# A change to a kernel

A Trainium2 kernel in raw Bass. Each change is traced through the code before it is run; then its result is given, and at the end why.

## The inputs

The reference program's inputs, by name, type and shape:

~~~text
r_gnn_feature: float32 [512, 128]
ids: int32 [512, 33]
tbl_0: float32 [12500, 128]
tbl_1: float32 [1000, 128]
tbl_2: float32 [1000, 128]
tbl_3: float32 [12500, 128]
tbl_4: float32 [1000, 128]
tbl_5: float32 [12500, 128]
tbl_6: float32 [1000, 128]
tbl_7: float32 [1000, 128]
tbl_8: float32 [1250, 128]
tbl_9: float32 [125000, 128]
tbl_10: float32 [1250, 128]
tbl_11: float32 [12500, 128]
tbl_12: float32 [1000, 128]
tbl_13: float32 [1000, 128]
tbl_14: float32 [1000, 128]
tbl_15: float32 [12500, 128]
tbl_16: float32 [12500, 128]
tbl_17: float32 [1000, 128]
tbl_18: float32 [1250, 128]
tbl_19: float32 [1000, 128]
tbl_20: float32 [1250, 128]
tbl_21: float32 [1250, 128]
tbl_22: float32 [1250, 128]
tbl_23: float32 [1250, 128]
tbl_24: float32 [1250, 128]
tbl_25: float32 [12500, 128]
tbl_26: float32 [12500, 128]
tbl_27: float32 [1250, 128]
tbl_28: float32 [1250, 128]
tbl_29: float32 [1250, 128]
tbl_30: float32 [1250, 128]
tbl_31: float32 [1250, 128]
tbl_32: float32 [1000, 128]
W_top1: float32 [384, 512]
b_top1: float32 [512]
W_top2: float32 [512, 256]
b_top2: float32 [256]
W_top3: float32 [256, 1]
L0_rec_attn_W: float32 [128, 128]
L0_rec_attn_b: float32 [128]
~~~

## The kernel

This version passes the check below. Lines that stand in the diff are not repeated here, as marked.

~~~python
from contextlib import ExitStack
import concourse.bass as bass
from concourse import mybir
F32 = mybir.dt.float32
I32 = mybir.dt.int32
ALU = mybir.AluOpType
ACT = mybir.ActivationFunctionType
AX = mybir.AxisListType
P = 128
FIELDS = 33
HOPS = FIELDS // 2
WIDE = FIELDS + HOPS
PAIRS = FIELDS * HOPS
HALF = PAIRS // 2
BATCH = 512
TILES = BATCH // P
QUADS = 4
STEPS = P // QUADS
BAND = FIELDS * WIDE
GROUP = 3
GPB = 3
ROWS = GROUP * GPB
POOLS = P // ROWS
LEFT = P - POOLS * ROWS
POOL_N = POOLS + 1
CHUNK = 4
CHUNKS = FIELDS // CHUNK + 1
BANKF = 512
# ... lines 29 to 35 stand in the diff
def flat(tensor_ap, offset, dims):
    return bass.AP(tensor=tensor_ap.tensor, offset=offset, ap=dims)
def build(nc, gnn, ids, tables, w_top1, b_top1, w_top2, b_top2, w_top3, attn_w, attn_b, out):
    fields_dram = nc.dram_tensor("fields_scratch", (BATCH * FIELDS, P), F32, kind="Internal").ap()
    band_dram = nc.dram_tensor("band_scratch", (P, BAND), F32, kind="Internal").ap()
    with ExitStack() as ctx:
        def sb(name, shape, dtype=F32):
            return ctx.enter_context(nc.sbuf_tensor(name, shape, dtype))
        def sem(name):
            return ctx.enter_context(nc.semaphore(name))
        idx = sb("idx", [P, TILES, FIELDS], I32)
        ring = sb("ring", [P, 2 * CHUNK, P])
        e_t = [sb(f"e_t{i}", [P, P, WIDE]) for i in range(2)]
        inner = sb("inner", [P, 2, QUADS, PAIRS])
        fm = sb("fm", [P, 2, QUADS, PAIRS])
        gnn_nat = sb("gnn_nat", [P, TILES, P])
        gnn_t = sb("gnn_t", [P, BATCH])
        attn_w_nat = sb("attn_w_nat", [P, P])
        attn_w_t = sb("attn_w_t", [P, P])
        ident = sb("ident", [P, P])
        gnn_diag = sb("gnn_diag", [P, STEPS, QUADS, 32])
        gnn_col = sb("gnn_col", [P, 2, QUADS, 32])
        neg_max = sb("neg_max", [P, 1])
        exp_sum = sb("exp_sum", [P, 1])
        inv_sum = sb("inv_sum", [P, 1])
        exps = sb("exps", [P, PAIRS])
        attn = sb("attn", [P, PAIRS])
        zeros = sb("zeros", [P, BAND])
# ... lines 64 to 76 stand in the diff
        x_ps = ctx.enter_context(nc.psum_tensor("x_ps", [P, 4, BANKF], F32))
        s_ps = ctx.enter_context(nc.psum_tensor("s_ps", [P, 2, BANKF], F32))
# ... lines 79 to 85 stand in the diff
        bands_zeroed = sem("bands_zeroed")
        setup_turned = sem("setup_turned")
        setup_copied = sem("setup_copied")
        gathered = [sem(f"gathered{i}") for i in range(2)]
        stored = [sem(f"stored{i}") for i in range(2)]
        turned = sem("turned")
        turn_copied = sem("turn_copied")
        diag_ready = sem("diag_ready")
        inner_ready = sem("inner_ready")
        col_ready = sem("col_ready")
        x_ready = sem("x_ready")
        fm_ready = sem("fm_ready")
        scores_done = sem("scores_done")
        max_ready = sem("max_ready")
        exp_done = sem("exp_done")
        inv_ready = sem("inv_ready")
        attn_ready = sem("attn_ready")
        band_stored = sem("band_stored")
        pool_loaded = [sem(f"pool_loaded{i}") for i in range(2)]
        pool_done = sem("pool_done")
        pool_read = sem("pool_read")
        pool_summed = sem("pool_summed")
        mlp_done = sem("mlp_done")
# ... lines 109 to 114 stand in the diff
        pool_per_batch = 16 * (1 + GROUP)
        pool_per_tile = [pool_per_batch * (POOLS // 2) + 16 * (1 + LEFT), pool_per_batch * (POOLS // 2)]
        def gathered_by(t, c):
            if c == CHUNKS - 1:
                return gathered_per_tile[0] * (t + 1)
            return gathered_per_tile[c % 2] * t + 16 * CHUNK * (c // 2 + 1)
        block = ctx.enter_context(nc.Block())
        @block.sync
        def _(sp):
# ... lines 124 to 131 stand in the diff
                    flat(fields_dram, t * P * FIELDS * P + c * (CHUNK * P), [[FIELDS * P, P], [1, width * P]]),
                    ring[:, half * CHUNK:half * CHUNK + width, :].rearrange("p f d -> p (f d)"),
                ).then_inc(stored[half], 16)
            def store_tile(t):
                with sp.Fori(0, CHUNKS // 2) as i:
                    for half in range(2):
# ... lines 138 to 144 stand in the diff
                             flat(fields_dram, (t * P + row) * (FIELDS * P),
                                  [[P, GROUP * FIELDS], [GROUP * FIELDS * P, GPB], [1, P]])
                             ).then_inc(pool_loaded[slot], 16)
                for r in range(GROUP):
                    sp.dma_start(band[r * FIELDS:(r + 1) * FIELDS, slot, :, r, :],
                                 flat(band_dram, row * BAND + r * BAND,
# ... lines 151 to 174 stand in the diff
                             ).then_inc(pool_loaded[0], 16)
                for r in range(LEFT):
# ... lines 177 to 189 stand in the diff
        @block.gpsimd
        def _(pool):
            pool.memset(ident[:, :], 0.0).then_inc(ident_zero, 1)
            pool.wait_ge(ident_zero, 1)
            pool.affine_select(out=ident[:, :], in_=ident[:, :], compare_op=ALU.not_equal, fill=1.0, base=0,
                               pattern=[[-1, P]], channel_multiplier=1).then_inc(ident_ready, 1)
            pool.wait_ge(ids_loaded, 16)
# ... lines 197 to 203 stand in the diff
                    for j in range(min(CHUNK, FIELDS - CHUNK * c)):
                        field = CHUNK * c + j
                        pool.indirect_dma_start(
                            ring[:, half * CHUNK + j, :], None, tables[field],
                            bass.IndirectOffsetOnAxis(ap=idx[:, t, field:field + 1], axis=0),
                        ).then_inc(gathered[half], 16)
# ... lines 210 to 253 stand in the diff
                pe.matmul(m_ps[:, 0, 0:LEFT * WIDE], rows[0:LEFT * FIELDS, 0, 0, :],
                          band[0:LEFT * FIELDS, 0, 0, 0:LEFT, :].rearrange("p r w -> p (r w)"),
                          start=True, stop=True).then_inc(pool_done, 1)
            def mlp_layer1(t):
# ... lines 258 to 282 stand in the diff
            pe.transpose(m_ps[:, 0, 0:P], attn_w_nat[:, :], ident[:, :]).then_inc(setup_turned, 1)
            for t in range(TILES):
                mm = pe.transpose(m_ps[:, 1, t * P:(t + 1) * P], gnn_nat[:, t, :], ident[:, :])
# ... lines 286 to 292 stand in the diff
                if t > 0:
                    scores(base - 1, 1, stop=True)
                pair_products(base + 1, 1)
# ... lines 296 to 301 stand in the diff
                if t > 0:
                    for s in (POOL_AT, POOL_AT + 1):
                        pair_products(base + s, s % 2)
                        scores(base + s - 1, (s - 1) % 2)
# ... lines 306 to 425 stand in the diff
                dve.tensor_copy(gnn_col[:, slot, :, :],
                                flat(gnn_diag[:, :, :, :], m * (QUADS * 32), [[STEPS * QUADS * 32, P], [32, QUADS], [1, 32]])
                                ).then_inc(col_ready, 1)
            def copy_chunk(t, field, half, width, count, again):
                dve.wait_ge(turned, count)
                src = flat(m_ps[:, :, :], half * BANKF, [[2 * BANKF, P], [1, P], [P, width]])
                e = e_t[t % 2][:, :, :]
                cp = dve.tensor_copy(flat(e, field, [[P * WIDE, P], [WIDE, P], [1, width]]), src)
# ... lines 434 to 491 stand in the diff
                    normalise(t - 1)
# ... lines 493 to 534 stand in the diff
    import numpy as np
    import concourse.bacc as bacc
    from concourse.bass_utils import run_bass_kernel_spmd
    nc = bacc.Bacc("TRN2", target_bir_lowering=False, num_devices=1)
    arrays, ap = {}, {}
    for name in _INS:
        a = np.ascontiguousarray(inputs[name])
        arrays[f"in_{name}"] = a
        ap[name] = nc.dram_tensor(f"in_{name}", a.shape, mybir.dt.from_np(a.dtype), kind="ExternalInput").ap()
    out = nc.dram_tensor("out_y", (BATCH, 1), F32, kind="ExternalOutput").ap()
    build(nc, ap["r_gnn_feature"], ap["ids"], [ap[f"tbl_{f}"] for f in range(FIELDS)], ap["W_top1"], ap["b_top1"],
          ap["W_top2"], ap["b_top2"], ap["W_top3"], ap["L0_rec_attn_W"], ap["L0_rec_attn_b"], out)
    result = run_bass_kernel_spmd(nc, [arrays], core_ids=[0])
    return result.results[0]["out_y"]
~~~

## The check

Each version is built for the chip and then run in the instruction-level simulator with its race detector on. The run must end, and the outputs must be finite and agree with the reference within bounds. A version can fail by a data race, a semaphore race, a deadlock, NaN or inf, wrong values, a read of memory that it has not written, or a refusal by the build. The simulator fills memory that was never written with NaN and refuses most reads of bytes that still belong to an earlier tile.

## Change 1, to the kernel above

~~~diff
--- before.py
+++ after.py
@@ -29,7 +29,15 @@
 SCALE = 100.0
 POOL_AT = 4
 TRANS_AT = 20
-MLP_AT = 29
+MLP1_AT, MLP2_AT = 29, 31
+MLP3_AT = 1
+LAST = TILES - 1
+L_MLP1, L_MLP2, L_MLP3 = 21, 23, 24
+L_POOL_AT = 25
+STAGE_M = (0, 18, 28, STEPS)
+L_BATCHES = (0, 8, 12)
+TAIL_ROW = ROWS * L_BATCHES[2]
+TAIL_GROUPS = (P - TAIL_ROW) // GROUP
 LAG = 2
 H1, H2 = 512, 256
 K1, C1, C2 = 3, H1 // P, H2 // P
@@ -64,13 +72,17 @@
         rows = sb("rows", [GROUP * FIELDS, 2, GPB, P])
         band = sb("band", [GROUP * FIELDS, 2, GPB, GROUP, WIDE])
         pooled = sb("pooled", [P, ROWS * WIDE])
-        attn_out = sb("attn_out", [P, P])
+        tail_rows = sb("tail_rows", [GROUP * FIELDS, TAIL_GROUPS + 1, P])
+        tail_band = sb("tail_band", [GROUP * FIELDS, TAIL_GROUPS + 1, GROUP, WIDE])
+        attn_out = sb("attn_out", [P, 2, P])
         w1 = sb("w1", [P, K1, H1])
         w2 = sb("w2", [P, C1, H2])
         w3 = sb("w3", [P, C2])
         b1 = sb("b1", [P, C1])
         b2 = sb("b2", [P, C2])
         ab = sb("ab", [P, 1])
+        h1_gnn = sb("h1_gnn", [P, C1, BATCH])
+        h1_sum = sb("h1_sum", [P, C1, P])
         h1 = sb("h1", [P, C1, P])
         h2 = sb("h2", [P, C2, P])
         y = sb("y", [1, BATCH])
@@ -79,7 +91,9 @@
         m_ps = ctx.enter_context(nc.psum_tensor("m_ps", [P, 2, BANKF], F32))
         ids_loaded = sem("ids_loaded")
         gnn_loaded = sem("gnn_loaded")
-        weights_loaded = sem("weights_loaded")
+        biases_loaded = sem("biases_loaded")
+        w1_loaded = sem("w1_loaded")
+        w23_loaded = sem("w23_loaded")
         ident_zero = sem("ident_zero")
         ident_ready = sem("ident_ready")
         cleared = sem("cleared")
@@ -109,6 +123,11 @@
         h1_ready = sem("h1_ready")
         h2_ready = sem("h2_ready")
         y_ready = sem("y_ready")
+        gnn_layer_done = sem("gnn_layer_done")
+        gnn_layer_read = sem("gnn_layer_read")
+        h1_summed = sem("h1_summed")
+        tail_rows_loaded = sem("tail_rows_loaded")
+        tail_band_loaded = sem("tail_band_loaded")
         y_stored = sem("y_stored")
         gathered_per_tile = [16 * (FIELDS - CHUNK * (CHUNKS // 2)), 16 * CHUNK * (CHUNKS // 2)]
         stored_per_tile = [16 * (CHUNKS - CHUNKS // 2), 16 * (CHUNKS // 2)]
@@ -124,8 +143,6 @@
             sp.dma_start(idx[:, :, :], ids.rearrange("(t p) f -> p t f", p=P)).then_inc(ids_loaded, 16)
             sp.dma_start(attn_w_nat[:, :], attn_w).then_inc(gnn_loaded, 16)
             sp.dma_start(gnn_nat[:, :, :], gnn.rearrange("(t p) a -> p t a", p=P)).then_inc(gnn_loaded, 16)
-            sp.wait_ge(cleared, 1)
-            sp.dma_start(band_dram, zeros[:, :]).then_inc(bands_zeroed, 16)
             def store_chunk(t, c, half, width, count):
                 sp.wait_ge(gathered[half], count)
                 sp.dma_start(
@@ -138,7 +155,15 @@
                         store_chunk(t, 2 * i + half, half, CHUNK,
                                     gathered_per_tile[half] * t + 16 * CHUNK + 16 * CHUNK * i)
                 store_chunk(t, CHUNKS - 1, 0, 1, gathered_by(t, CHUNKS - 1))
-            def load_pool(t, k, slot, free_at, row):
+            def store_bands(stage, m0, m1):
+                sp.wait_ge(attn_ready, stage + 1)
+                for q in range(QUADS):
+                    sp.dma_start(flat(band_dram, (QUADS * m0 + q) * BAND + 1,
+                                      [[QUADS * BAND, m1 - m0], [WIDE + 1, FIELDS], [1, HOPS]]),
+                                 attn[32 * q + m0:32 * q + m1, :].rearrange("b (i k) -> b i k", k=HOPS)
+                                 ).then_inc(band_stored, 16)
+                sp.wait_ge(band_stored, 16 * QUADS * (stage + 1))
+            def load_pool(t, slot, free_at, row):
                 if free_at is not None:
                     sp.wait_ge(pool_done, free_at)
                 sp.dma_start(rows[:, slot, :, :],
@@ -151,24 +176,13 @@
                                       [[WIDE, FIELDS], [GROUP * BAND, GPB], [1, WIDE]])
                                  ).then_inc(pool_loaded[slot], 16)
             def pool_inputs(t):
-                if t == 0:
-                    sp.wait_ge(bands_zeroed, 16)
-                    sp.wait_ge(cleared, 3)
-                else:
-                    for slot in range(2):
-                        sp.wait_ge(pool_loaded[slot], pool_per_tile[slot] * t)
-                sp.wait_ge(attn_ready, t + 1)
-                sp.dma_start(flat(band_dram, 1, [[BAND, P], [WIDE + 1, FIELDS], [1, HOPS]]),
-                             attn[:, :].rearrange("b (i k) -> b i k", k=HOPS)).then_inc(band_stored, 16)
                 for half in range(2):
                     sp.wait_ge(stored[half], stored_per_tile[half] * (t + 1))
-                sp.wait_ge(band_stored, 16 * (t + 1))
                 for k in range(2):
-                    load_pool(t, k, k, POOL_N * t if t else None, ROWS * k)
+                    load_pool(t, k, POOL_N * t if t else None, ROWS * k)
                 with sp.Fori(1, POOLS // 2) as i:
                     for slot in range(2):
-                        load_pool(t, 2 * i + slot, slot, 2 * i + (POOL_N * t + slot - 1),
-                                  2 * ROWS * i + ROWS * slot)
+                        load_pool(t, slot, 2 * i + (POOL_N * t + slot - 1), 2 * ROWS * i + ROWS * slot)
                 sp.wait_ge(pool_done, POOL_N * t + POOLS - 1)
                 sp.dma_start(rows[0:LEFT * FIELDS, 0, 0, :],
                              flat(fields_dram, (t * P + POOLS * ROWS) * FIELDS * P, [[P, LEFT * FIELDS], [1, P]])
@@ -177,13 +191,37 @@
                     sp.dma_start(band[r * FIELDS:(r + 1) * FIELDS, 0, 0, r, :],
                                  flat(band_dram, (POOLS * ROWS + r) * BAND, [[WIDE, FIELDS], [1, WIDE]])
                                  ).then_inc(pool_loaded[0], 16)
+                for slot in range(2):
+                    sp.wait_ge(pool_loaded[slot], pool_per_tile[slot] * (t + 1))
             store_tile(0)
-            for t in range(TILES):
-                if t > 0:
-                    pool_inputs(t - 1)
-                if t + 1 < TILES:
-                    store_tile(t + 1)
-            pool_inputs(TILES - 1)
+            sp.wait_ge(cleared, 4)
+            sp.dma_start(band_dram, zeros[:, :]).then_inc(bands_zeroed, 16)
+            store_tile(1)
+            sp.wait_ge(bands_zeroed, 16)
+            for t in range(LAST):
+                store_bands(t, 0, STEPS)
+                pool_inputs(t)
+                if t + 2 < TILES:
+                    store_tile(t + 2)
+            for half in range(2):
+                sp.wait_ge(stored[half], stored_per_tile[half] * TILES)
+            first = (LAST * P + TAIL_ROW) * FIELDS * P
+            sp.dma_start(tail_rows[:, 0:TAIL_GROUPS, :],
+                         flat(fields_dram, first, [[P, GROUP * FIELDS], [GROUP * FIELDS * P, TAIL_GROUPS], [1, P]])
+                         ).then_inc(tail_rows_loaded, 16)
+            sp.dma_start(tail_rows[0:LEFT * FIELDS, TAIL_GROUPS, :],
+                         flat(fields_dram, first + TAIL_GROUPS * GROUP * FIELDS * P, [[P, LEFT * FIELDS], [1, P]])
+                         ).then_inc(tail_rows_loaded, 16)
+            for stage in range(2):
+                store_bands(LAST + stage, STAGE_M[stage], STAGE_M[stage + 1])
+                for k in range(L_BATCHES[stage], L_BATCHES[stage + 1]):
+                    load_pool(LAST, k % 2, POOL_N * LAST + max(k - 1, 0), ROWS * k)
+            store_bands(LAST + 2, STAGE_M[2], STAGE_M[3])
+            for r in range(GROUP):
+                groups = TAIL_GROUPS + (r < LEFT)
+                sp.dma_start(tail_band[r * FIELDS:(r + 1) * FIELDS, 0:groups, r, :],
+                             flat(band_dram, (TAIL_ROW + r) * BAND, [[WIDE, FIELDS], [GROUP * BAND, groups], [1, WIDE]])
+                             ).then_inc(tail_band_loaded, 16)
             sp.wait_ge(y_ready, TILES)
             sp.dma_start(out.rearrange("b o -> o b"), y[:, :]).then_inc(y_stored, 16)
             sp.wait_ge(y_stored, 16)
@@ -197,7 +235,7 @@
             for t in range(TILES):
                 for c in range(CHUNKS):
                     half = c % 2
-                    before = CHUNKS * t + (c - 2 if c >= 2 else c - 1 if c == 0 else c - 2)
+                    before = CHUNKS * t + (c - 1 if c == 0 else c - 2)
                     if before >= 0:
                         pool.wait_ge(turned, before + 1)
                         pool.wait_ge(stored[half], stored_per_tile[half] * t + 16 * (c // 2))
@@ -210,44 +248,48 @@
         @block.tensor
         def _(pe):
             def pair_products(n, slot, first=False):
-                pe.wait_ge(inner_ready, n + 1)
                 for q in range(QUADS):
-                    if not (first and q < 2):
-                        pe.wait_ge(fm_ready, QUADS * n + (q - 1))
+                    if first:
+                        pe.wait_ge(inner_ready, q + 1)
+                    elif q == 0:
+                        pe.wait_ge(inner_ready, QUADS * n + QUADS)
                     for h in range(2):
-                        mm = pe.matmul(x_ps[:, 2 * (q % 2) + h, 0:HALF], attn_w_t[:, :],
-                                       inner[:, slot, q, h * HALF:(h + 1) * HALF], start=True, stop=True)
-                    mm.then_inc(x_ready, 1)
-            def scores(n, slot, start=False, stop=False):
-                pe.wait_ge(fm_ready, QUADS * n + QUADS)
+                        if not (first and q < 2):
+                            pe.wait_ge(fm_ready, 2 * QUADS * n + (2 * q + h - 3))
+                        pe.matmul(x_ps[:, 2 * (q % 2) + h, 0:HALF], attn_w_t[:, :],
+                                  inner[:, slot, q, h * HALF:(h + 1) * HALF], start=True, stop=True
+                                  ).then_inc(x_ready, 1)
+            def scores(n, slot, start=False, stop=False, reopened=False):
+                pe.wait_ge(fm_ready, 2 * QUADS * n + 2 * QUADS)
                 pe.wait_ge(col_ready, n + 1)
                 for h in range(2):
                     for q in range(QUADS):
                         mm = pe.matmul(s_ps[32 * q:32 * q + 32, h, 0:HALF], gnn_col[:, slot, q, :],
-                                       fm[:, slot, q, h * HALF:(h + 1) * HALF], start=start, stop=stop)
+                                       fm[:, slot, q, h * HALF:(h + 1) * HALF], start=start, stop=stop,
+                                       skip_group_check=reopened)
                 mm.then_inc(scores_done, 1)
-            def turn_chunk(t, c, half, width, count, copied):
+            def turn_chunk(half, width, count, copied):
                 pe.wait_ge(gathered[half], count)
                 if copied is not None:
                     pe.wait_ge(turn_copied, copied)
                 for j in range(width):
                     mm = pe.transpose(m_ps[:, half, j * P:(j + 1) * P], ring[:, half * CHUNK + j, :], ident[:, :])
                 mm.then_inc(turned, 1)
-            def pool_batch(loaded, slot):
+            def pool_batch(loaded, slot, read):
                 pe.wait_ge(pool_loaded[slot], loaded)
+                if read is not None:
+                    pe.wait_ge(pool_read, read)
                 for g in range(GPB):
                     mm = pe.matmul(m_ps[:, slot, g * GROUP * WIDE:(g + 1) * GROUP * WIDE], rows[:, slot, g, :],
                                    band[:, slot, g, :, :].rearrange("p r w -> p (r w)"), start=True, stop=True)
                 mm.then_inc(pool_done, 1)
             def pool_first(t, k):
-                if k == 0:
-                    pe.wait_ge(turn_copied, CHUNKS * min(t + 2, TILES))
-                    if t > 0:
+                if t > 0:
+                    if k == 0:
+                        pe.wait_ge(y_ready, t)
+                    else:
                         pe.wait_ge(h2_ready, C2 * t)
-                else:
-                    if t > 0:
-                        pe.wait_ge(y_ready, t)
-                pool_batch(pool_per_tile[k] * t + pool_per_batch, k)
+                pool_batch(pool_per_tile[k] * t + pool_per_batch, k, None)
             def pool_left(t):
                 pe.wait_ge(pool_loaded[0], pool_per_tile[0] * (t + 1))
                 pe.wait_ge(pool_read, POOL_N * t + POOLS - 1)
@@ -258,25 +300,21 @@
                 pe.wait_ge(pool_summed, POOL_N * (t + 1))
                 if t + 2 < TILES:
                     pe.wait_ge(turn_copied, CHUNKS * (t + 3) - 1)
-                g_cols = gnn_t[:, t * P:(t + 1) * P]
                 for c in range(C1):
-                    for n, (k, rhs) in enumerate(((0, g_cols), (2, g_cols), (1, attn_out[:, :]))):
-                        mm = pe.matmul(m_ps[:, 1, c * P:(c + 1) * P], w1[:, k, c * P:(c + 1) * P], rhs,
-                                       start=(n == 0), stop=(n == K1 - 1))
+                    mm = pe.matmul(m_ps[:, 1, c * P:(c + 1) * P], w1[:, 1, c * P:(c + 1) * P],
+                                   attn_out[:, t % 2, :], start=True, stop=True)
                 mm.then_inc(mlp_done, 1)
             def mlp_layer2(t):
-                pe.wait_ge(h1_ready, C1 * (t + 1))
-                if t + 2 < TILES:
-                    pe.wait_ge(turn_copied, CHUNKS * (t + 3))
+                pe.wait_ge(h1_ready, t + 1)
                 for c in range(C2):
                     for k in range(C1):
-                        mm = pe.matmul(m_ps[:, 0, c * P:(c + 1) * P], w2[:, k, c * P:(c + 1) * P], h1[:, k, :],
+                        mm = pe.matmul(m_ps[:, 1, c * P:(c + 1) * P], w2[:, k, c * P:(c + 1) * P], h1[:, k, :],
                                        start=(k == 0), stop=(k == C1 - 1))
                 mm.then_inc(mlp_done, 1)
             def mlp_layer3(t):
                 pe.wait_ge(h2_ready, C2 * (t + 1))
                 for k in range(C2):
-                    mm = pe.matmul(m_ps[0:1, 1, 0:P], w3[:, k:k + 1], h2[:, k, :], start=(k == 0), stop=(k == C2 - 1))
+                    mm = pe.matmul(m_ps[0:1, 0, 0:P], w3[:, k:k + 1], h2[:, k, :], start=(k == 0), stop=(k == C2 - 1))
                 mm.then_inc(mlp_done, 1)
             pe.wait_ge(ident_ready, 1)
             pe.wait_ge(gnn_loaded, 32)
@@ -286,7 +324,17 @@
             mm.then_inc(setup_turned, 1)
             pe.wait_ge(setup_copied, 2)
             for c in range(CHUNKS):
-                turn_chunk(0, c, c % 2, min(CHUNK, FIELDS - CHUNK * c), gathered_by(0, c), c - 1 if c >= 2 else None)
+                turn_chunk(c % 2, min(CHUNK, FIELDS - CHUNK * c), gathered_by(0, c), c - 1 if c >= 2 else None)
+                if c >= CHUNKS - 1 - C1 and c < CHUNKS - 1:
+                    part = c - (CHUNKS - 1 - C1)
+                    if part == 0:
+                        pe.wait_ge(w1_loaded, 16)
+                    for k in (0, 2):
+                        mm = pe.matmul(x_ps[:, part, :], w1[:, k, part * P:(part + 1) * P], gnn_t[:, :],
+                                       start=(k == 0), stop=(k == 2))
+                    mm.then_inc(gnn_layer_done, 1)
+            pe.wait_ge(gnn_layer_read, C1)
+            pe.wait_ge(w23_loaded, 32)
             for t in range(TILES):
                 base = STEPS * t
                 pair_products(base, 0, first=(t == 0))
@@ -296,6 +344,8 @@
                 if t > 0:
                     pe.wait_ge(exp_done, t)
                 scores(base, 0, start=True)
+                if t >= 2:
+                    mlp_layer3(t - 2)
                 for s in (2, 3):
                     pair_products(base + s, s % 2)
                     scores(base + s - 1, (s - 1) % 2)
@@ -306,120 +356,151 @@
                         pool_first(t - 1, s - POOL_AT)
                 with pe.Fori(1 if t > 0 else 0, POOLS // 2) as i:
                     for j in range(2):
-                        n = 2 * i + (base + POOL_AT + j)
-                        pair_products(n, j)
+                        pair_products(2 * i + (base + POOL_AT + j), j)
                         scores(2 * i + (base + POOL_AT + j - 1), 1 - j)
                         if t > 0:
-                            pe.wait_ge(pool_read, 2 * i + (POOL_N * (t - 1) + j - 1))
-                            pool_batch(pool_per_batch * i + (pool_per_tile[j] * (t - 1) + pool_per_batch), j)
+                            pool_batch(pool_per_batch * i + (pool_per_tile[j] * (t - 1) + pool_per_batch), j,
+                                       2 * i + (POOL_N * (t - 1) + j - 1))
+                if t == LAST:
+                    break
                 for s in (18, 19):
                     pair_products(base + s, s % 2)
                     scores(base + s - 1, (s - 1) % 2)
                     if t > 0 and s == 18:
                         pool_left(t - 1)
-                last = t + 1 == TILES
-                if not last:
-                    for s in (TRANS_AT, TRANS_AT + 1):
-                        pair_products(base + s, s % 2)
-                        scores(base + s - 1, (s - 1) % 2)
-                        c = s - TRANS_AT
-                        if t > 0:
-                            pe.wait_ge(pool_read, POOL_N * t)
-                        turn_chunk(t + 1, c, c, CHUNK, gathered_by(t + 1, c), CHUNKS * (t + 1))
-                with pe.Fori(0 if last else 1, CHUNKS // 2) as i:
+                for s in (TRANS_AT, TRANS_AT + 1):
+                    pair_products(base + s, s % 2)
+                    scores(base + s - 1, (s - 1) % 2)
+                    c = s - TRANS_AT
+                    if t > 0:
+                        pe.wait_ge(pool_read, POOL_N * t)
+                    turn_chunk(c, CHUNK, gathered_by(t + 1, c), CHUNKS * (t + 1))
+                with pe.Fori(1, CHUNKS // 2) as i:
                     for j in range(2):
                         pair_products(2 * i + (base + TRANS_AT + j), j)
                         scores(2 * i + (base + TRANS_AT + j - 1), 1 - j)
-                        if not last:
-                            turn_chunk(t + 1, None, j, CHUNK,
-                                       16 * CHUNK * i + (gathered_per_tile[j] * (t + 1) + 16 * CHUNK),
-                                       2 * i + (CHUNKS * (t + 1) + j - 1))
+                        turn_chunk(j, CHUNK, 16 * CHUNK * i + (gathered_per_tile[j] * (t + 1) + 16 * CHUNK),
+                                   2 * i + (CHUNKS * (t + 1) + j - 1))
                 for s in range(28, STEPS):
                     pair_products(base + s, s % 2)
                     scores(base + s - 1, (s - 1) % 2)
-                    if not last and s == 28:
-                        turn_chunk(t + 1, CHUNKS - 1, 0, 1, gathered_by(t + 1, CHUNKS - 1), CHUNKS * (t + 1) + 7)
-                    if t > 0 and s >= MLP_AT:
-                        (mlp_layer1, mlp_layer2, mlp_layer3)[s - MLP_AT](t - 1)
-            t = TILES - 1
-            scores(STEPS * TILES - 1, 1, stop=True)
-            pool_first(t, 0)
-            pool_first(t, 1)
-            with pe.Fori(1, POOLS // 2) as i:
-                for j in range(2):
-                    pe.wait_ge(pool_read, 2 * i + (POOL_N * t + j - 1))
-                    pool_batch(pool_per_batch * i + (pool_per_tile[j] * t + pool_per_batch), j)
-            pool_left(t)
-            mlp_layer1(t)
-            mlp_layer2(t)
-            mlp_layer3(t)
+                    if s == 28:
+                        turn_chunk(0, 1, gathered_by(t + 1, CHUNKS - 1), CHUNKS * (t + 1) + 7)
+                    if t > 0 and s == MLP1_AT:
+                        mlp_layer1(t - 1)
+                    if t > 0 and s == MLP2_AT:
+                        mlp_layer2(t - 1)
+            base = STEPS * LAST
+            def own_pool(k):
+                if k < 2:
+                    pool_first(LAST, k)
+                else:
+                    pool_batch(pool_per_tile[k % 2] * LAST + pool_per_batch * (k // 2 + 1), k % 2,
+                               POOL_N * LAST + k - 1)
+            for s in range(POOL_AT + POOLS, STEPS):
+                pair_products(base + s, s % 2)
+                if s - 1 in STAGE_M:
+                    pe.wait_ge(exp_done, LAST + STAGE_M.index(s - 1))
+                scores(base + s - 1, (s - 1) % 2, stop=s in STAGE_M, reopened=s - 1 >= STAGE_M[1])
+                if s == POOL_AT + POOLS:
+                    pool_left(LAST - 1)
+                if s == L_MLP1:
+                    mlp_layer1(LAST - 1)
+                if s == L_MLP2:
+                    mlp_layer2(LAST - 1)
+                if s == L_MLP3:
+                    mlp_layer3(LAST - 1)
+                if s >= L_POOL_AT:
+                    own_pool(s - L_POOL_AT)
+            scores(STEPS * TILES - 1, 1, stop=True, reopened=True)
+            for k in range(STEPS - L_POOL_AT, L_BATCHES[2]):
+                own_pool(k)
+            pe.wait_ge(tail_rows_loaded, 32)
+            pe.wait_ge(tail_band_loaded, 16 * GROUP)
+            for g in range(TAIL_GROUPS + 1):
+                whole = g < TAIL_GROUPS
+                n_rows = GROUP if whole else LEFT
+                mm = pe.matmul(x_ps[:, g // GPB, (g % GPB) * GROUP * WIDE:((g % GPB) * GROUP + n_rows) * WIDE],
+                               tail_rows[0:n_rows * FIELDS, g, :],
+                               tail_band[0:n_rows * FIELDS, g, 0:n_rows, :].rearrange("p r w -> p (r w)"),
+                               start=True, stop=True)
+                if g % GPB == GPB - 1 or not whole:
+                    mm.then_inc(pool_done, 1)
+            mlp_layer1(LAST)
+            mlp_layer2(LAST)
+            mlp_layer3(LAST)
         @block.scalar
         def _(act):
-            act.dma_start(ab[:, :], attn_b.rearrange("(p o) -> p o", o=1)).then_inc(weights_loaded, 16)
-            act.dma_start(w1[:, :, :], w_top1.rearrange("(k p) n -> p k n", p=P)).then_inc(weights_loaded, 16)
-            act.dma_start(w2[:, :, :], w_top2.rearrange("(k p) n -> p k n", p=P)).then_inc(weights_loaded, 16)
+            act.dma_start(ab[:, :], attn_b.rearrange("(p o) -> p o", o=1)).then_inc(biases_loaded, 16)
+            act.dma_start(b1[:, :], b_top1.rearrange("(c p) -> p c", p=P),
+                          allow_slow_non_contiguous=True).then_inc(biases_loaded, 16)
+            act.dma_start(b2[:, :], b_top2.rearrange("(c p) -> p c", p=P),
+                          allow_slow_non_contiguous=True).then_inc(biases_loaded, 16)
+            act.wait_ge(turned, 2)
+            act.dma_start(w1[:, :, :], w_top1.rearrange("(k p) n -> p k n", p=P)).then_inc(w1_loaded, 16)
+            act.wait_ge(turned, 5)
+            act.dma_start(w2[:, :, :], w_top2.rearrange("(k p) n -> p k n", p=P)).then_inc(w23_loaded, 16)
             act.dma_start(w3[:, :], w_top3.rearrange("(k p) o -> p (k o)", p=P),
-                          allow_slow_non_contiguous=True).then_inc(weights_loaded, 16)
-            act.dma_start(b1[:, :], b_top1.rearrange("(c p) -> p c", p=P),
-                          allow_slow_non_contiguous=True).then_inc(weights_loaded, 16)
-            act.dma_start(b2[:, :], b_top2.rearrange("(c p) -> p c", p=P),
-                          allow_slow_non_contiguous=True).then_inc(weights_loaded, 16)
-            def relus(n, slot, first=False, behind_first_row=None):
+                          allow_slow_non_contiguous=True).then_inc(w23_loaded, 16)
+            def relus(n, slot, first=False, stage=None):
                 for q in range(QUADS):
-                    act.wait_ge(x_ready, QUADS * n + (q + 1))
-                    if q == 0 and not first:
-                        act.wait_ge(scores_done, n - 1)
-                    act.activation(fm[:, slot, q, :].rearrange("p (h n) -> p h n", h=2),
-                                   x_ps[:, 2 * (q % 2):2 * (q % 2) + 2, 0:HALF],
-                                   ACT.Relu, bias=ab[:, 0:1]).then_inc(fm_ready, 1)
-                    if q == 0 and behind_first_row is not None:
-                        exp_rows(behind_first_row)
-            def exp_rows(t):
-                act.wait_ge(max_ready, t + 1)
-                if t > 0:
-                    act.wait_ge(attn_ready, t)
+                    for h in range(2):
+                        act.wait_ge(x_ready, 2 * QUADS * n + (2 * q + h + 1))
+                        if q == 0 and h == 0 and not first:
+                            act.wait_ge(scores_done, n - 1)
+                        act.activation(fm[:, slot, q, h * HALF:(h + 1) * HALF], x_ps[:, 2 * (q % 2) + h, 0:HALF],
+                                       ACT.Relu, bias=ab[:, 0:1]).then_inc(fm_ready, 1)
+                    if q == 0 and stage is not None:
+                        exp_rows(stage)
+            def exp_rows(stage):
+                act.wait_ge(max_ready, stage + 1)
+                if stage > 0:
+                    act.wait_ge(attn_ready, stage)
                 act.activation(exps[:, :].rearrange("p (h n) -> p h n", h=2), s_ps[:, :, 0:HALF], ACT.Exp,
                                bias=neg_max[:, 0:1], accum_out=exp_sum[:, 0:1]).then_inc(exp_done, 1)
-            def mlp_relu(t, layer, width, bank, bias, h, ready):
-                act.wait_ge(mlp_done, 3 * t + layer)
-                for c in range(width):
-                    act.activation(h[:, c, :], m_ps[:, bank, c * P:(c + 1) * P], ACT.Relu,
-                                   bias=bias[:, c:c + 1]).then_inc(ready, 1)
+            def mlp_relu2(t):
+                act.wait_ge(mlp_done, 3 * t + 2)
+                for c in range(C2):
+                    act.activation(h2[:, c, :], m_ps[:, 1, c * P:(c + 1) * P], ACT.Relu,
+                                   bias=b2[:, c:c + 1]).then_inc(h2_ready, 1)
             def mlp_out(t):
                 act.wait_ge(mlp_done, 3 * t + 3)
-                act.activation(y[0:1, t * P:(t + 1) * P], m_ps[0:1, 1, 0:P], ACT.Copy).then_inc(y_ready, 1)
-            act.wait_ge(weights_loaded, 16 * 6)
+                act.activation(y[0:1, t * P:(t + 1) * P], m_ps[0:1, 0, 0:P], ACT.Copy).then_inc(y_ready, 1)
+            act.wait_ge(biases_loaded, 48)
+            for c in range(C1):
+                act.wait_ge(gnn_layer_done, c + 1)
+                act.activation(h1_gnn[:, c, :], x_ps[:, c, :], ACT.Identity,
+                               bias=b1[:, c:c + 1]).then_inc(gnn_layer_read, 1)
             for t in range(TILES):
                 base = STEPS * t
                 relus(base, 0, first=(t == 0))
-                relus(base + 1, 1, first=(t == 0), behind_first_row=t - 1 if t > 0 else None)
-                with act.Fori(1, 14) as i:
+                relus(base + 1, 1, first=(t == 0), stage=t - 1 if t > 0 else None)
+                if t >= 2:
+                    mlp_out(t - 2)
+                with act.Fori(1, 9 if t == LAST else 14) as i:
                     for j in range(2):
                         relus(2 * i + (base + j), j)
-                for s in range(28, STEPS):
-                    relus(base + s, s % 2)
-                    if t > 0 and s == MLP_AT:
-                        mlp_relu(t - 1, 1, C1, 1, b1, h1, h1_ready)
-                    if t > 0 and s == MLP_AT + 1:
-                        mlp_relu(t - 1, 2, C2, 0, b2, h2, h2_ready)
-                    if t > 0 and s == MLP_AT + 2:
+                for s in range(18 if t == LAST else 28, STEPS):
+                    relus(base + s, s % 2,
+                          stage=LAST + STAGE_M.index(s - 1) - 1 if t == LAST and s - 1 in STAGE_M else None)
+                    if t > 0 and s == (L_MLP2 if t == LAST else MLP2_AT):
+                        mlp_relu2(t - 1)
+                    if t == LAST and s == L_MLP3:
                         mlp_out(t - 1)
-            t = TILES - 1
-            exp_rows(t)
-            mlp_relu(t, 1, C1, 1, b1, h1, h1_ready)
-            mlp_relu(t, 2, C2, 0, b2, h2, h2_ready)
-            mlp_out(t)
+            exp_rows(LAST + 2)
+            mlp_relu2(LAST)
+            mlp_out(LAST)
         @block.vector
         def _(dve):
             def product(n, slot, t, m, first=False):
                 if not first:
-                    dve.wait_ge(x_ready, QUADS * n - QUADS)
+                    dve.wait_ge(x_ready, 2 * QUADS * n - 2 * QUADS)
                 e = e_t[t % 2][:, :, :]
                 dve.tensor_tensor(
                     inner[:, slot, :, :].rearrange("p q (i k) -> p q i k", k=HOPS),
-                    flat(e, m * WIDE, [[P * WIDE, P], [32 * WIDE, QUADS], [1, FIELDS], [0, HOPS]]),
-                    flat(e, m * WIDE + 1, [[P * WIDE, P], [32 * WIDE, QUADS], [1, FIELDS], [1, HOPS]]),
-                    ALU.mult).then_inc(inner_ready, 1)
+                    flat(e, m * (QUADS * WIDE), [[P * WIDE, P], [WIDE, QUADS], [1, FIELDS], [0, HOPS]]),
+                    flat(e, m * (QUADS * WIDE) + 1, [[P * WIDE, P], [WIDE, QUADS], [1, FIELDS], [1, HOPS]]),
+                    ALU.mult).then_inc(inner_ready, QUADS)
             def column(n, slot, m, first=False):
                 if not first:
                     dve.wait_ge(scores_done, n - 1)
@@ -434,58 +515,75 @@
                 if again:
                     cp = dve.tensor_copy(flat(e, field + FIELDS, [[P * WIDE, P], [WIDE, P], [1, width]]), src)
                 cp.then_inc(turn_copied, 1)
-            def pool_sum(t, count, slot, row, n_rows):
+            def pool_sum(t, count, bank, row, n_rows):
                 dve.wait_ge(pool_done, count)
-                dve.tensor_tensor(pooled[:, 0:n_rows * WIDE], m_ps[:, slot, 0:n_rows * WIDE],
+                dve.tensor_tensor(pooled[:, 0:n_rows * WIDE], bank[:, 0:n_rows * WIDE],
                                   flat(e_t[t % 2][:, :, :], row * WIDE, [[P * WIDE, P], [1, n_rows * WIDE]]),
                                   ALU.mult).then_inc(pool_read, 1)
                 dve.wait_ge(pool_read, count)
-                dve.tensor_reduce(flat(attn_out[:, :], row, [[P, P], [1, n_rows]]),
+                dve.tensor_reduce(flat(attn_out[:, :, :], (t % 2) * P + row, [[2 * P, P], [1, n_rows]]),
                                   pooled[:, 0:n_rows * WIDE].rearrange("p (r w) -> p r w", w=WIDE),
                                   AX.X, ALU.add).then_inc(pool_summed, 1)
                 dve.wait_ge(pool_summed, count)
-            def row_max(t):
-                dve.wait_ge(scores_done, STEPS * (t + 1))
-                if t > 0:
-                    dve.wait_ge(exp_done, t)
+            def own_pool_sum(k):
+                pool_sum(LAST, POOL_N * LAST + k + 1, m_ps[:, k % 2, :], ROWS * k, ROWS)
+            def row_max(stage, steps):
+                dve.wait_ge(scores_done, steps)
+                if stage > 0:
+                    dve.wait_ge(exp_done, stage)
                 dve.tensor_reduce(neg_max[:, 0:1], s_ps[:, :, 0:HALF], AX.XY, ALU.max,
                                   negate=True).then_inc(max_ready, 1)
-            def normalise(t):
-                dve.wait_ge(exp_done, t + 1)
+            def normalise(stage):
+                dve.wait_ge(exp_done, stage + 1)
                 dve.reciprocal(inv_sum[:, :], exp_sum[:, :]).then_inc(inv_ready, 1)
-                dve.wait_ge(inv_ready, t + 1)
-                if t > 0:
-                    dve.wait_ge(band_stored, 16 * t)
+                dve.wait_ge(inv_ready, stage + 1)
+                if stage > 0:
+                    dve.wait_ge(band_stored, 16 * QUADS * stage)
                 dve.tensor_scalar(attn[:, :], exps[:, :], inv_sum[:, 0:1], SCALE, ALU.mult,
                                   ALU.mult).then_inc(attn_ready, 1)
-            dve.memset(zeros[:, :], 0.0).then_inc(cleared, 1)
-            dve.memset(gnn_diag[:, :, :, :], 0.0).then_inc(cleared, 1)
-            dve.memset(band[:, :, :, :, :], 0.0).then_inc(cleared, 1)
+            def mlp_relu1(t):
+                dve.wait_ge(mlp_done, 3 * t + 1)
+                dve.tensor_tensor(h1_sum[:, :, :], m_ps[:, 1, :].rearrange("p (c b) -> p c b", c=C1),
+                                  h1_gnn[:, :, t * P:(t + 1) * P], ALU.add).then_inc(h1_summed, 1)
+                dve.wait_ge(h1_summed, t + 1)
+                dve.tensor_scalar(h1[:, :, :], h1_sum[:, :, :], 0.0, None, ALU.max).then_inc(h1_ready, 1)
             dve.wait_ge(setup_turned, 1)
             dve.tensor_copy(attn_w_t[:, :], m_ps[:, 0, 0:P]).then_inc(setup_copied, 1)
             dve.wait_ge(setup_turned, 2)
             dve.tensor_copy(gnn_t[:, :], m_ps[:, 1, :]).then_inc(setup_copied, 1)
+            dve.memset(gnn_diag[:, :, :, :], 0.0).then_inc(cleared, 1)
+            dve.memset(band[:, :, :, :, :], 0.0).then_inc(cleared, 1)
+            dve.memset(tail_band[:, :, :, :], 0.0).then_inc(cleared, 1)
+            dve.memset(zeros[:, :], 0.0).then_inc(cleared, 1)
             for c in range(CHUNKS):
                 copy_chunk(0, CHUNK * c, c % 2, min(CHUNK, FIELDS - CHUNK * c), c + 1, c < HOPS // CHUNK)
+            dve.wait_ge(gnn_layer_read, C1)
             for t in range(TILES):
                 base = STEPS * t
+                dve.wait_ge(turn_copied, CHUNKS * (t + 1))
                 if t == 0:
+                    e = e_t[0][:, :, :]
+                    for q in range(QUADS):
+                        dve.tensor_tensor(
+                            inner[:, 0, q, :].rearrange("p (i k) -> p i k", k=HOPS),
+                            flat(e, q * WIDE, [[P * WIDE, P], [1, FIELDS], [0, HOPS]]),
+                            flat(e, q * WIDE + 1, [[P * WIDE, P], [1, FIELDS], [1, HOPS]]),
+                            ALU.mult).then_inc(inner_ready, 1)
                     dve.wait_ge(setup_copied, 2)
-                    dve.wait_ge(cleared, 2)
+                    dve.wait_ge(cleared, 1)
                 else:
+                    product(base, 0, t, 0)
                     dve.wait_ge(col_ready, base)
                 dve.tensor_copy(flat(gnn_diag[:, :, :, :], 0,
                                      [[STEPS * QUADS * 32, P], [32, QUADS], [QUADS * 32 + 1, STEPS]]),
-                                gnn_t[:, t * P:(t + 1) * P].rearrange("a (q m) -> a q m", q=QUADS)
+                                gnn_t[:, t * P:(t + 1) * P].rearrange("a (m q) -> a q m", q=QUADS)
                                 ).then_inc(diag_ready, 1)
-                dve.wait_ge(turn_copied, CHUNKS * (t + 1))
-                product(base, 0, t, 0, first=(t == 0))
                 dve.wait_ge(diag_ready, t + 1)
                 column(base, 0, 0, first=(t == 0))
                 product(base + 1, 1, t, 1, first=(t == 0))
                 column(base + 1, 1, 1, first=(t == 0))
                 if t > 0:
-                    row_max(t - 1)
+                    row_max(t - 1, STEPS * t)
                 product(base + 2, 0, t, 2)
                 column(base + 2, 0, 2)
                 if t > 0:
@@ -493,42 +591,63 @@
                 for s in (3, 4, 5):
                     product(base + s, s % 2, t, s)
                     column(base + s, s % 2, s)
-                if t > 1:
-                    dve.wait_ge(mlp_done, 3 * (t - 2) + 1)
+                if t > 2:
+                    dve.wait_ge(mlp_done, 3 * (t - 3) + 1)
                 with dve.Fori(0, POOLS // 2) as i:
                     for j in range(2):
                         s0 = POOL_AT + LAG + j
                         product(2 * i + (base + s0), j, t, 2 * i + s0)
                         column(2 * i + (base + s0), j, 2 * i + s0)
                         if t > 0:
-                            pool_sum(t - 1, 2 * i + (POOL_N * (t - 1) + j + 1), j, 2 * ROWS * i + ROWS * j, ROWS)
+                            pool_sum(t - 1, 2 * i + (POOL_N * (t - 1) + j + 1), m_ps[:, j, :],
+                                     2 * ROWS * i + ROWS * j, ROWS)
+                if t == LAST:
+                    break
                 for s in (20, 21):
                     product(base + s, s % 2, t, s)
                     column(base + s, s % 2, s)
                     if t > 0 and s == 20:
-                        pool_sum(t - 1, POOL_N * t, 0, POOLS * ROWS, LEFT)
+                        pool_sum(t - 1, POOL_N * t, m_ps[:, 0, :], POOLS * ROWS, LEFT)
                 for first_chunk, last_chunk in ((0, HOPS // CHUNK), (HOPS // CHUNK, CHUNKS - 1)):
                     with dve.Fori(first_chunk // 2, last_chunk // 2) as i:
                         for j in range(2):
                             s0 = TRANS_AT + LAG + j
                             product(2 * i + (base + s0), j, t, 2 * i + s0)
                             column(2 * i + (base + s0), j, 2 * i + s0)
-                            if t + 1 < TILES:
-                                copy_chunk(t + 1, 2 * CHUNK * i + CHUNK * j, j, CHUNK,
-                                           2 * i + (CHUNKS * (t + 1) + j + 1), first_chunk == 0)
+                            copy_chunk(t + 1, 2 * CHUNK * i + CHUNK * j, j, CHUNK,
+                                       2 * i + (CHUNKS * (t + 1) + j + 1), first_chunk == 0)
                 for s in (30, 31):
                     product(base + s, s % 2, t, s)
                     column(base + s, s % 2, s)
-                    if t + 1 < TILES and s == 30:
+                    if s == 30:
                         copy_chunk(t + 1, FIELDS - 1, 0, 1, CHUNKS * (t + 2), False)
-            t = TILES - 1
-            row_max(t)
-            normalise(t)
-            dve.wait_ge(mlp_done, 3 * (t - 1) + 1)
-            with dve.Fori(0, POOLS // 2) as i:
-                for j in range(2):
-                    pool_sum(t, 2 * i + (POOL_N * t + j + 1), j, 2 * ROWS * i + ROWS * j, ROWS)
-            pool_sum(t, POOL_N * (t + 1), 0, POOLS * ROWS, LEFT)
+                    if t > 0 and s == MLP1_AT + LAG:
+                        mlp_relu1(t - 1)
+            base = STEPS * LAST
+            for s in range(20, STEPS):
+                if s - LAG in STAGE_M:
+                    row_max(LAST + STAGE_M.index(s - LAG) - 1, base + s - LAG)
+                product(base + s, s % 2, LAST, s)
+                column(base + s, s % 2, s)
+                if s - LAG in STAGE_M:
+                    normalise(LAST + STAGE_M.index(s - LAG) - 1)
+                if s == 20:
+                    pool_sum(LAST - 1, POOL_N * LAST, m_ps[:, 0, :], POOLS * ROWS, LEFT)
+                if s == L_MLP1 + LAG:
+                    mlp_relu1(LAST - 1)
+                    dve.wait_ge(mlp_done, 3 * (LAST - 2) + 1)
+                if s >= L_POOL_AT + LAG:
+                    own_pool_sum(s - LAG - L_POOL_AT)
+            own_pool_sum(STEPS - LAG - L_POOL_AT)
+            row_max(LAST + 2, STEPS * TILES)
+            own_pool_sum(STEPS - LAG - L_POOL_AT + 1)
+            normalise(LAST + 2)
+            for k in range(STEPS - L_POOL_AT, L_BATCHES[2]):
+                own_pool_sum(k)
+            for k in range(L_BATCHES[2], POOL_N):
+                pool_sum(LAST, POOL_N * LAST + k + 1, x_ps[:, k - L_BATCHES[2], :], ROWS * k,
+                         ROWS if k < POOLS else LEFT)
+            mlp_relu1(LAST)
 _INS = (["r_gnn_feature", "ids"] + [f"tbl_{f}" for f in range(FIELDS)]
         + ["W_top1", "b_top1", "W_top2", "b_top2", "W_top3", "L0_rec_attn_W", "L0_rec_attn_b"])
 def kernel(**inputs):
~~~

### Trace

1. Hunks in order.
- Constants: STAGE_M=(0,18,28,32), L_BATCHES=(0,8,12), TAIL_ROW=108, TAIL_GROUPS=6.
- SBUF: tail_rows, tail_band, h1_gnn, h1_sum; attn_out doubled.
- Semaphores: weight loads split in three; five more added.
- SP: staged band stores; the zeroing of `band_dram` moved behind `store_tile(0)`; tail loads.
- Pool: an equivalent `before`.
- PE: x_ready and fm_ready become per half bank; GNN part of layer 1 precomputed in x_ps; layer 2 moves to m_ps bank 1, layer 3 to bank 0; last tile unrolled.
- ACT: per-half relus, staged exp, Identity into h1_gnn.
- DVE: rows remapped from 32q+m to 4m+q; inner_ready +4; mlp_relu1; staged row_max and normalise.

2. Space. The new buffers add 3584+4116+8192+2048+512 bytes, and all listed tensors come to about 164 KB per partition, far below the roughly 208 KiB. PSUM stays at 4+2+2=8 banks.

3. Row mapping. The product reads `m * (QUADS * WIDE)` with q step WIDE, so row 4m+q. The diagonal uses `"a (m q) -> a q m"`, the same row. Scores land on partition 32q+m, and the store sends `attn[32 * q + m0:32 * q + m1]` to DRAM row 4*m0+q with step 4 rows. All four sites agree.

4. Half-bank handshake. Bank 2(q%2)+h was last read by relu (q-2,h), whose completion is count 8n+2(q-2)+h+1 = 8n+2q+h-3; that is the constant in the wait. For q=0,h=0 it names the previous step's q=2,h=0. ACT waits 8n+2q+h+1, the matching matmul. DVE reuses an inner slot at x_ready 8n-8, meaning step n-2 finished. fm is guarded by `scores_done, n - 1`, and scores wait 8n+8.

5. inner_ready. Step 0 gives four +1s, with PE waiting q+1; step 1 adds 4 and PE waits 8. The values match. Is +4 from a compute instruction legal? The Trainium skill's quick reference says compute semaphores increment by 1, which leaves a residual build risk; the printed lines do not settle it.

6. First tile. PE does turn c=4, then waits w1_loaded; ACT issues w1 after turned≥2 and w2 after turned≥5, and turned=5 comes from that same c=4, before PE's wait. Parts 0..3 fill x_ps banks 0..3, 512 fp32 each, exactly one bank. PE waits `gnn_layer_read, C1` before pair products overwrite them. b1 is covered by biases_loaded 48. The sum k=0,2 plus attention k=1 equals the old layer.

7. Were the removed waits in pool_first needed? It once waited turn_copied. DVE now waits `turn_copied, CHUNKS * (t + 1)` before product(base), and PE cannot pass pair_products(base) without that inner_ready. The same chain covers mlp_layer3(t-2) into bank 0, whose last occupant was chunk 8.

8. m_ps banks. Layer 1 at s=29 waits turn_copied 9(t+2)-1: chunk 7, the last in bank 1, is copied. Layer 2 reuses bank 1 after h1_ready, behind h1_summed. The next bank 1 user is pool_first k=1, which waits h2_ready; bank 0's is k=0, which waits y_ready. At t=3 these are h2_ready≥4 and y_ready≥2; the own batches need 6 and 3, met by s=23 and s=24. No two engines meet in a bank.

9. attn_out slots. pool_sum(2) reuses slot 0 after mlp_done≥1; pool_sum(3) reuses slot 1 after `3 * (LAST - 2) + 1`=4, layer 1 of tile 1. mlp_done increments stay ordered L1,L2,L3 per tile, since L3(t-2) precedes L1(t-1).

10. SP order. Tile 2's stores follow pool_inputs(0), whose loads need pool_done up to 13. PE reaches those during tile 1, steps 4..17, before its turns at s=20. Tile 1's gathers need tile 0's and tile 1's stores, issued before any attn_ready wait. No cycle. Can `stored` be met by a later tile's increment? Pool waits for the earlier store before regathering that half, so same-half stores are serial.

11. Stages of the last tile. Scores 17 have stop=True; at s=19 PE waits exp_done≥4 before scores 18. ACT in step 19 does q=0, then exp_rows(3); DVE at s=20 first does row_max(3) on scores_done 96+18, already issued by PE at s=18. So max, exp, scores 18, column 20, normalise(3) follow. At s=29 exp_done≥5: DVE first finishes s=29 including own_pool_sum(2), whose batch 2 PE issued at s=27; row_max(4) then runs. Closed without a cycle.

12. Reopening without start. By the Trainium skill's PSUM page, a matmul without first_mm adds where the bit is set, and stop clears nothing. Step 0 wrote all 32 rows of each quadrant, and foreign rows receive products with zeros, so unfinished rows are finite zeros; their softmax is computed but not stored. `skip_group_check=reopened` covers steps 18..31.

13. DRAM rows. Stage 0 stores rows 0..71, batches 0..7 read 0..71. Stage 1 stores 72..111, batches 8..11 read 72..107. Stage 2 stores 112..127, the tail reads 108..127. In-flight reads of 54..71 or 90..107 never meet the next store. Each store_bands waits for all four DMAs; normalise waits 64*stage before overwriting attn.

14. Own batches. Load k waits pool_done 45+k-1, batch k-2. Batch k waits pool_read 45+k-1, sum k-2. End: DVE sum 5, row_max(5), sum 6, normalise(5) needing band_stored 320. SP reaches that store after load 7 at pool_done 51, batch 5, issued at PE s=30. No wait points back to normalise(5).

15. Tail. g=0..6 goes to x_ps banks 0,0,0,1,1,1,2; increments make pool_done 58,59,60, which sums k=12,13,14 await at rows 108,117,126. Scores 31 waited all fm_ready, so x_ps is free. tail_band is zeroed before cleared 4, awaited by SP; group 6 loads r<2 and reads 66 partitions, all written.

16. New DVE work. mlp_relu1 takes one PSUM input and one SBUF input, legal. Its second instruction waits h1_summed. h1 is rewritten after mlp_done 3t+1, past the previous layer 2.

17. Weighing. No race, cycle or wrong index found. Residual risks are the +4 increment and the group-check argument. The riskiest new access is PE resuming s_ps after a partial softmax, closed by `pe.wait_ge(exp_done, LAST + STAGE_M.index(s - 1))`. The forecast is a pass.

Verdict before the run: it passes the check (chance of passing: 85 in 100).

### Result

The version passed the check.

## Why change 1 passed

A near version failed with a semaphore race:

~~~text
SemaphoreRace: Activation (I-3859) increments semaphore 103:weights_loaded from 16 to 32 and is not ordered after PE (I-1044)'s wait for it >= 16, which can be met by Activation (I-3857) (incremented it to 16) and also by this update: on hardware the wait may pass after either.
~~~

From that version to this one (the hunks that bear on the fault; 4 others are left out):

~~~diff
--- before.py
+++ after.py
@@ -93,5 +93,6 @@
         gnn_loaded = sem("gnn_loaded")
         biases_loaded = sem("biases_loaded")
-        weights_loaded = sem("weights_loaded")
+        w1_loaded = sem("w1_loaded")
+        w23_loaded = sem("w23_loaded")
         ident_zero = sem("ident_zero")
         ident_ready = sem("ident_ready")
@@ -327,5 +329,5 @@
                     part = c - (CHUNKS - 1 - C1)
                     if part == 0:
-                        pe.wait_ge(weights_loaded, 16)
+                        pe.wait_ge(w1_loaded, 16)
                     for k in (0, 2):
                         mm = pe.matmul(x_ps[:, part, :], w1[:, k, part * P:(part + 1) * P], gnn_t[:, :],
@@ -333,5 +335,5 @@
                     mm.then_inc(gnn_layer_done, 1)
             pe.wait_ge(gnn_layer_read, C1)
-            pe.wait_ge(weights_loaded, 48)
+            pe.wait_ge(w23_loaded, 32)
             for t in range(TILES):
                 base = STEPS * t
@@ -436,9 +438,9 @@
                           allow_slow_non_contiguous=True).then_inc(biases_loaded, 16)
             act.wait_ge(turned, 2)
-            act.dma_start(w1[:, :, :], w_top1.rearrange("(k p) n -> p k n", p=P)).then_inc(weights_loaded, 16)
+            act.dma_start(w1[:, :, :], w_top1.rearrange("(k p) n -> p k n", p=P)).then_inc(w1_loaded, 16)
             act.wait_ge(turned, 5)
-            act.dma_start(w2[:, :, :], w_top2.rearrange("(k p) n -> p k n", p=P)).then_inc(weights_loaded, 16)
+            act.dma_start(w2[:, :, :], w_top2.rearrange("(k p) n -> p k n", p=P)).then_inc(w23_loaded, 16)
             act.dma_start(w3[:, :], w_top3.rearrange("(k p) o -> p (k o)", p=P),
-                          allow_slow_non_contiguous=True).then_inc(weights_loaded, 16)
+                          allow_slow_non_contiguous=True).then_inc(w23_loaded, 16)
             def relus(n, slot, first=False, stage=None):
                 for q in range(QUADS):
~~~

The easiest place to break was the wait for `w1` ahead of the precomputed GNN part. PE turns chunk 4, which raises `turned` to 5, and only then waits. ACT holds the `w2` load only behind `act.wait_ge(turned, 5)`. So the loads of `w2` and `w3` may already be in flight while PE waits for `w1`.

In the near version all three loads incremented `weights_loaded`, and PE waited for 16. The message says that this wait can be met by the update to 16 and also by the unordered one from 16 to 32. The two Activation instructions are likely the `w1` and `w2` loads. The Trainium skill's DMA page gives the chip's reason: engines finish independently, so increments of two DMAs in flight can fill one count before the first has landed.

The passing version waits `pe.wait_ge(w1_loaded, 16)` on a semaphore that only the `w1` load increments. `pe.wait_ge(w23_loaded, 32)` asks for the full total of its two loads, and `act.wait_ge(biases_loaded, 48)` for that of its three. No partial count of a shared semaphore is left here.

The 4 hunks left out are not printed. The message names nothing but the race on `weights_loaded`, so no run shown here tells whether the `stop` and `reopened` arguments on the staged scores are needed.

The trace in hindsight. The forecast was right. Step 6 came closest to the deciding place: it placed `turned`=5 before PE's wait for `w1_loaded`, so the `w2` load may overlap that wait. It did not go on to say that this overlap, with the `w2` load not ordered after the `w1` load's completion either, makes a wait for 16 on a shared semaphore a race, and step 17 named the reopened `s_ps` as riskiest instead.

The pass settles two doubts for the build and the simulator: `then_inc(inner_ready, QUADS)` on a compute instruction, and `skip_group_check=reopened`. The quick reference's rule that compute semaphores increment by 1 stands beside an accepted increment of 4; the chip was not run. Steps 11, 13 and 14 recount correctly: stage 3 at 96+18, rows 0..71, 72..111 and 112..127, and `band_stored` 320.

To carry over. When a change waits for the first of several DMA loads early, check whether later loads on the same semaphore can be issued before that wait passes and before the first load has been waited for elsewhere. If so, they must be held until one of these has happened, or the early load needs its own semaphore, or the wait must ask for the total of all of them.
